# A change to a kernel

A Trainium2 kernel in raw Bass. Each change is traced through the code before it is run; then its result is given, and at the end why.

## The inputs

From the reference program:

~~~python
kernel_name = 'mk_flamingo_gated_d1_seqx_r4_3ae2ac'
~~~

The reference program's inputs, by name, type and shape:

~~~text
x: float32 [8, 512, 256]
ctx_1024: float32 [8, 512, 256]
g_xattn: float32 [1]
g_ffn: float32 [1]
L0_xattn_Wq: float32 [256, 256]
L0_xattn_bq: float32 [256]
L0_xattn_Wk: float32 [256, 256]
L0_xattn_bk: float32 [256]
L0_xattn_Wv: float32 [256, 256]
L0_xattn_bv: float32 [256]
L0_xattn_Wo: float32 [256, 256]
L0_xattn_bo: float32 [256]
L0_ffn_clip_x: float32 [1]
L0_ffn_clip_down: float32 [1]
L0_ffn_w_gate: float32 [704, 256]
L0_ffn_w_up: float32 [704, 256]
L0_ffn_w_down: float32 [256, 704]
~~~

## The kernel

This version passes the check below. Parts that the changes do not touch are left out, as marked.

~~~python
from contextlib import ExitStack
import concourse.bass as bass
from concourse import mybir
F32 = mybir.dt.float32
BF16 = mybir.dt.bfloat16
I16 = mybir.dt.int16
ALU = mybir.AluOpType
ACT = mybir.ActivationFunctionType
AX = mybir.AxisListType
RMAX = bass.bass_isa.ReduceOp.max
P = 128
B, S, D, H = 8, 512, 256, 16
DK = D // H
NC = S // P
DC = D // P
CT = B * P
BANK = 512
# ... lines 18 to 40 left out
def copy_rows(sp, k_stack, q_stack, what, k_copied, q_copied, heads=slice(0, H)):
# ... lines 42 to 45 left out
def bcast_rows(vec, n):
    return vec.rearrange("(a n) -> a n", a=1).to_broadcast([P, n])
# ... lines 48 to 55 left out
class Chain:
    def __init__(self, eng, sem):
        self.eng, self.sem, self.n = eng, sem, 0
    def __call__(self, ins):
        self.n += 1
        ins.then_inc(self.sem, 1)
        self.eng.wait_ge(self.sem, self.n)
KRING = 4
PARTS = 3
NT = NC * B
# ... lines 66 to 71 stand in the diff
    if even is not None:
        sp.dma_start(even[0:HALF], rows(k_stack, 2 * p)).then_inc(loaded, 16)
    if both is not None:
        for j in range(2):
            sp.dma_start(both[j * HALF:(j + 1) * HALF], rows(q_stack, 2 * p + j)).then_inc(loaded, 16)
    if odd is not None:
        sp.dma_start(odd[HALF:P], rows(k_stack, 2 * p + 1)).then_inc(loaded, 16)
def prepare(nc, sem, x, ctx_in, wq, bq, wk, bk, wv, bv, wg, wu, wd, k_stack, q_stack, keep):
    wT, wd_T, w_scale, wd_row = keep["wT"], keep["wd_T"], keep["w_scale"], keep["wd_row"]
    stacked, vpad, xb, cb, drow, drq = (keep[n] for n in ("stacked", "vpad", "xb", "cb", "drow", "drq"))
# ... lines 82 to 84 left out
    with ExitStack() as es:
        def sb(name, shape, dt=F32):
            return es.enter_context(nc.sbuf_tensor(name, shape, dt))
# ... lines 88 to 93 left out
        wq_s = sb("wq_s", [P, DC, D])
        wk_s = sb("wk_s", [P, DC, D])
        wv_s = sb("wv_s", [P, DC, D])
        bv_s = sb("bv_s", [P, D])
        rest = sb("rest", [P, UB, BANK])
        parts = sb("parts", [P, GB, 3, CT], BF16)
        wrow = sb("wrow", [P, 2 * IC, D])
        wrq = sb("wrq", [P, 2 * IC, D], BF16)
        wq_p = sb("wq_p", [P, DC, D])
        wk_p = sb("wk_p", [P, DC, D])
# ... lines 104 to 114 left out
        psT = es.enter_context(nc.psum_tensor("psT", [P, 2, BANK], F32))
        psP = es.enter_context(nc.psum_tensor("psP", [P, PSLOTS, BANK], F32))
        psV = es.enter_context(nc.psum_tensor("psV", [P, 2, BANK], F32))
        s = {n: sem(n) for n in (
            "wk_loaded", "wq_loaded", "b_loaded", "v_w_loaded", "ffn_w_loaded", "v_projected", "v_stored", "id_f", "id_b", "ones_set", "var_ready", "root_ready",
# ... lines 120 to 122 left out
        x_loaded = [sem(f"x_loaded{i}") for i in range(2)]
        c_loaded = [sem(f"c_loaded{i}") for i in range(2)]
# ... lines 125 to 157 left out
        with nc.Block() as block:
            @block.sync
            def _(sp):
                def load_ctx(c):
                    sp.dma_start(cb[:, c % 2], c_v[c]).then_inc(c_loaded[c % 2], 16)
                def load_x(c):
                    sp.dma_start(xb[:, c % 2], x_v[c]).then_inc(x_loaded[c % 2], 16)
# ... lines 165 to 173 left out
                sp.dma_start(bv_s[:], bcast_rows(bv, D)).then_inc(s["v_w_loaded"], 16)
                load_ctx(1)
                load_x(1)
                for i, w in enumerate((wg, wu)):
# ... lines 178 to 183 left out
                for c in range(NC):
# ... lines 185 to 188 left out
                    for g in range(GROUPS):
# ... lines 190 to 200 left out
                        h0 = dc * (H // DC)
                        for r in written:
                            sp.dma_start(stack[c, h0:h0 + H // DC, r * DK:(r + 1) * DK, :].rearrange("h d x -> d h x"),
# ... lines 204 to 207 left out
            def _(pool):
                pool.memset(ones[:], 1.0).then_inc(s["ones_set"], 1)
# ... lines 210 to 212 left out
                pool.memset(keep["zero_w"][:], 0.0).then_inc(s["zeros_set"], 1)
                for u in range(NC * UN):
                    g, n = u // 2, u % 2
                    col = slice(n * BANK, (n + 1) * BANK)
                    pool.wait_ge(s["part2_ready"], u + 1)
                    nc.gpsimd.tensor_tensor(parts[:, g % GB, 2, col], rest[:, u % UB, :], parts[:, g % GB, 1, col],
# ... lines 219 to 223 left out
                pool.memset(vpad.rearrange("p c b (r e d) -> p (c b r) e d", e=3, d=DK)[:, :, 1, :], 0.0
                            ).then_inc(s["v_zeroed"], 1)
            @block.tensor
            def _(pe):
# ... lines 228 to 248 left out
                def project(c, i):
# ... lines 250 to 259 left out
                    for kc in range(DC):
                        last = nc.tensor.matmul(psP[:, u % PSLOTS, :], w_p[:, kc, dc * P:(dc + 1) * P],
                                                aT[:, kc, n * BANK:(n + 1) * BANK],
                                                start=kc == 0, stop=kc == DC - 1)
                    last.then_inc(s["projected"], 1)
                def project_v(v):
                    c, b2 = v // (B // 2), v % (B // 2)
# ... lines 267 to 270 left out
                    for j in range(2):
                        b = 2 * b2 + j
                        for kc in range(DC):
                            last = nc.tensor.matmul(psV[:, v % 2, j * D:(j + 1) * D],
                                                    cT[:, c % 2, kc, b * P:(b + 1) * P], wv_s[:, kc, :],
                                                    start=kc == 0, stop=kc == DC - 1)
# ... lines 277 to 297 left out
                pe.wait_ge(s["ones_set"], 1)
# ... lines 299 to 316 left out
                pe.wait_ge(s["ones_set"], 1)
# ... lines 318 to 322 left out
            def _(act):
# ... lines 324 to 326 left out
                def copy_ctx(k):
# ... lines 328 to 332 left out
                    nc.scalar.activation(cT[:, c % 2, w // 2, (w % 2) * BANK:(w % 2 + 1) * BANK],
                                         psT[:, k % 2, :], ACT.Copy).then_inc(s["c_copied"], 1)
                def store_weights(t):
                    act.wait_ge(s["w_turned"], t + 1)
                    if t < 2 * IC:
                        nc.scalar.activation(
                            wT[:, t // IC, :, (t % IC) * P:(t % IC + 1) * P],
                            psT[:, t % 2, :].bitcast(BF16)[:, 0:2 * P].rearrange("p (c n) -> p c n", n=P),
                            ACT.Copy).then_inc(s["w_stored"], 1)
                    else:
                        nc.scalar.activation(wd_T[:, t - 2 * IC, :], psT[:, t % 2, :].bitcast(BF16)[:, 0:D],
                                             ACT.Copy).then_inc(s["w_stored"], 1)
                def second_part(u):
                    g, n = u // 2, u % 2
                    act.wait_ge(s["rest_ready"], u + 1)
                    nc.scalar.activation(parts[:, g % GB, 1, n * BANK:(n + 1) * BANK], rest[:, u % UB, :],
                                         ACT.Copy).then_inc(s["part2_ready"], 1)
                act.wait_ge(s["ones_set"], 1)
                nc.scalar.activation(warm[:], ones[:, 0:B], ACT.Sqrt).then_inc(s["warmed"], 1)
                def permute(w_p, w_s, loaded):
                    act.wait_ge(s[loaded], 16)
                    nc.scalar.activation(w_p[:].rearrange("p c (e d h) -> p (c e) d h", e=DC, d=DK),
                                         w_s[:].rearrange("p c (e h d) -> p (c e) d h", e=DC, d=DK),
                                         ACT.Copy).then_inc(s["w_permuted"], 1)
# ... lines 357 to 361 left out
                for c in range(NC):
                    for i in range(UN):
# ... lines 364 to 370 left out
                        nc.scalar.activation(parts[:, g % GB, 0, n * BANK:(n + 1) * BANK], psP[:, u % PSLOTS, :],
# ... lines 372 to 388 left out
                nc.scalar.activation(wd_row[:], psT[:, 0, 0:D], ACT.Copy).then_inc(s["w_stored"], 1)
            @block.vector
            def _(dve):
                step = Chain(dve, s["chain"])
                def variance(c):
                    xc = xb[:, c % 2]
                    dve.wait_ge(x_loaded[c % 2], 16 * (c // 2 + 1))
# ... lines 396 to 414 left out
                def copy_x(k):
# ... lines 416 to 419 left out
                    nc.vector.tensor_copy(xT[:, c % 2, w // 2, (w % 2) * BANK:(w % 2 + 1) * BANK],
                                          psT[:, k % 2, :]).then_inc(s["x_copied"], 1)
                def store_v(v):
                    c, b2 = v // (B // 2), v % (B // 2)
# ... lines 424 to 426 left out
                    for j in range(2):
                        last = nc.vector.tensor_tensor(
                            vpad[:, c, 2 * b2 + j, :].rearrange("p (r e d) -> p r e d", e=3, d=DK)[:, :, 0:3:2, :],
                            psV[:, v % 2, j * D:(j + 1) * D].rearrange("p (r e d) -> p r e d", e=2, d=DK),
# ... lines 431 to 469 left out
                for c in range(NC):
                    for i in range(UN):
# ... lines 472 to 477 left out
                        nc.vector.scalar_tensor_tensor(
                            out=rest[:, u % UB, :], in0=psP[:, u % PSLOTS, :], scalar=(bk_s, bq_s)[m][:, dc:dc + 1],
                            in1=parts[:, g % GB, 0, n * BANK:(n + 1) * BANK], op0=ALU.add, op1=ALU.subtract
# ... lines 481 to 496 left out
def maxima(nc, sem, k_stack, q_stack, keep):
    shift, stacked = keep["shift"], keep["stacked"]
    LANES = 2
# ... lines 500 to 503 left out
    COUPLES = H // 2
    with ExitStack() as es:
        def head_tile(name):
            return es.enter_context(nc.sbuf_tensor(name, [P, NC, CT], BF16))
# ... lines 508 to 510 left out
        copies = es.enter_context(nc.sbuf_tensor("copies", [P, RING, COPIED, LANES * S], BF16))
        high = es.enter_context(nc.sbuf_tensor("high", [P, NC, LANES * S], BF16))
        ps = es.enter_context(nc.psum_tensor("ps_max", [P, NC, LANES * S], F32))
        even_loaded, odd_loaded = ([sem(f"{n}{i}") for i in range(2)] for n in ("even_loaded", "odd_loaded"))
        scored, copied, direct, updated, tiles_zeroed, folded = (
            sem(n) for n in ("max_scored", "max_copied", "max_direct", "max_updated", "tiles_zeroed", "max_folded"))
        with nc.Block() as block:
            @block.sync
            def _(sp):
                early = list(EARLY_COPIES)
                for p in range(COUPLES):
                    if p >= 2:
                        sp.wait_ge(scored, 2 * (p - 1) * UNITS)
# ... lines 524 to 531 left out
                sp.wait_ge(scored, (H - 2) * UNITS)
                for h in range(H):
# ... lines 534 to 537 left out
            def _(pe):
                for g in range(H * GROUPS):
# ... lines 540 to 550 left out
                    for kc in range(NC):
                        if g and kc == COPIED:
                            pe.wait_ge(direct, g)
                        elif g:
                            pe.wait_ge(copied, g * COPIED + (kc + 1 - COPIED))
                        for j in range(LANES):
                            b = bp * LANES + j
                            last = nc.tensor.matmul(
                                ps[:, kc, j * S:(j + 1) * S], k_head[:, kc, b * P:(b + 1) * P],
                                q_both[p % 2].rearrange("p c (b q) -> p c b q", q=P)[:, :, b, :], start=True, stop=True)
                        last.then_inc(scored, 1)
            @block.gpsimd
            def _(pool):
                zeros = (k_odd[0], slice(0, HALF)), (k_even[1], slice(HALF, P)), (k_odd[1], slice(0, HALF))
                for n, (tile, rows) in enumerate(zeros):
# ... lines 566 to 569 left out
            def _(act):
                for g in range(H * GROUPS):
                    if g > RING:
                        act.wait_ge(updated, g - RING)
                    for kc in range(COPIED):
                        act.wait_ge(scored, g * NC + (kc + 1))
                        dst = copies[:, g % RING, kc, :] if g else high[:, kc, :]
                        nc.scalar.activation(dst, ps[:, kc, :], ACT.Copy).then_inc(copied, 1)
            @block.vector
            def _(dve):
                for g in range(H * GROUPS):
                    dve.wait_ge(scored, g * NC + NC)
                    if g == 0:
                        nc.vector.tensor_copy(high[:, COPIED, :], ps[:, COPIED, :]).then_inc(direct, 1)
                        continue
                    dve.wait_ge(direct, g)
                    nc.vector.tensor_tensor(high[:, COPIED, :], ps[:, COPIED, :], high[:, COPIED, :], ALU.max
# ... lines 587 to 592 left out
                dve.wait_ge(updated, GROUPS * H - 1)
                dve.wait_ge(direct, GROUPS * H)
                nc.vector.tensor_tensor(shift[:], high[:, :, 0:S], high[:, :, S:2 * S], ALU.max).then_inc(folded, 1)
def store_sums(sp, rows_out, out_s, stored, some=range(B)):
    for b in some:
        rows = slice(32 * (b % (B // 2)), 32 * (b % (B // 2) + 1))
        sp.dma_start(rows_out[:, :, b, :].rearrange("a (r p) q -> p (a r) q", p=32),
                     out_s[rows, :].rearrange("p (r b q) -> p r b q", b=2, q=P)[:, :, b // (B // 2), :]).then_inc(stored, 16)
def attend(nc, sem, k_stack, q_stack, out_parts, ffn_small, x_first, keep):
    vpad, shift, ks, qs, out_s = keep["vpad"], keep["shift"], keep["ks"], keep["qs"], keep["out_s"]
    k_loaded, q_loaded, stored = keep["k_loaded"], keep["q_loaded"], keep["stored"]
    HB = B // 2
    STEPS = NC * H
    ALL = NC * STEPS
    PAIRS = H // 2
    CHUNK = NC * PAIRS
    ALL_PAIRS = NC * CHUNK
    LAG = 10
    RING = 11
    BLOCKS = 2 * B
    QP = P // 2
    SCORES = 3
    BO_STEPS = 5
    BANKS = 4
    BANK_HEADS = H // BANKS
    STORE_AT = 26
    BANK_PAIRS = BANK_HEADS // 2
    GATHER_AT = [LAG - PAIRS + BANK_PAIRS * (j + 1) for j in range(BANKS)]
    Q_STEPS = {STEPS - H + h + 2 * h // 3: h for h in range(H)}
    POOL_BLOCKS = (8, 14, 13, 13, 13, 13, 13, 13)
    END_BLOCKS = 6
    GROUPS = ((0, 1), (2, 3), (4, 5), (6,), (7,))
    def pool_share(p):
        return END_BLOCKS if p >= ALL_PAIRS - PAIRS else POOL_BLOCKS[p % PAIRS]
    def groups(r):
        for group in GROUPS:
            p = r * PAIRS + group[0]
# ... lines 630 to 636 left out
    FIRST_PRESET = 4 * LAG + 4
    def preset(n):
        return n % 4 == 0 and FIRST_PRESET <= n < 4 * ALL_PAIRS
    def shift_at(qc, kc):
        return keep["shift"][:, kc, bass.ds(qc * P, P)].rearrange("p (a q) -> p a q", a=1)
    with ExitStack() as es:
        def sb(name, shape, dt=F32):
            return es.enter_context(nc.sbuf_tensor(name, shape, dt))
        e = sb("e", [P, RING, QP, BLOCKS, 2])
        partial = sb("partial", [P, QP, len(GROUPS) + 1, 2])
# ... lines 647 to 655 stand in the diff
                                       "bo_split"))
        def e_at(p, z0, z1):
            return e[:, p % RING, :, z0:z1, :]
        def by_pairs(vec, n):
            return vec.rearrange("p (q a i) -> p q a i", a=1, i=2).to_broadcast([P, QP, n, 2])
        with nc.Block() as block:
            @block.sync
            def _(sp):
                def chunk(qc, first, last):
                    for i in range(STEPS):
# ... lines 666 to 669 left out
                        sp.wait_ge(scored, qc * (2 * STEPS) + (2 * i + 2))
                        nxt = (i + KRING) % STEPS
                        late = qc * STEPS + i
                        if first and nxt and nxt % H == 0:
                            sp.wait_ge(keep["k_copied"][nxt // H], copied_pieces(0, nxt // H))
                        sp.dma_start(ks[:, nxt % KRING, :], k_stack[nxt // H, nxt % H]
                                     ).then_inc(k_loaded[nxt % KRING], 16)
                        if late in LATE_STEPS:
                            what, half = LATE_STEPS[late]
                            copy_rows(sp, k_stack, q_stack, what, keep["k_copied"], keep["q_copied"],
                                      slice(half * PAIRS, (half + 1) * PAIRS))
# ... lines 681 to 689 left out
                def store(qc, b):
                    if b == 0:
                        sp.wait_ge(gathered, BANKS * (qc + 1))
                    store_sums(sp, out_parts[bass.ds(qc, 1)], out_s, stored, (b,))
                wo, bo, *scalars = ffn_small
                sp.dma_start(out_s[:, 0:D], bcast_rows(bo, D)).then_inc(bo_loaded, 16)
                chunk(0, True, False)
                for qc in range(1, NC - 1):
                    chunk(qc, False, False)
                chunk(NC - 1, False, True)
# ... lines 700 to 711 stand in the diff
                    kc, h = i // H, i % H
                    n = qc * (2 * STEPS) + 2 * i + half
                    bank = ps[n % SCORES]
                    if half == 0:
                        pe.wait_ge(k_loaded[i % KRING], (qc * (STEPS // KRING) + (i // KRING + 1)) * 16)
                        if kc == 0:
                            pe.wait_ge(q_loaded[h], (qc + 1) * 16)
                    if n >= SCORES:
                        pe.wait_ge(exped, n - SCORES + 1)
                    if preset(n):
                        pe.wait_ge(shift_set, (n - FIRST_PRESET) // 4 + 1)
                    else:
                        nc.tensor.matmul(bank[:], minus[:], shift_at(qc, kc).to_broadcast([P, HB, P]),
                                         start=True, stop=False, skip_group_check=True)
                    for j in range(HB):
                        b = half * HB + j
                        last = nc.tensor.matmul(bank[:, j * P:(j + 1) * P], ks[:, i % KRING, b * P:(b + 1) * P],
                                                qs[:, h, b * P:(b + 1) * P], start=False, stop=j == HB - 1,
                                                skip_group_check=True)
                    last.then_inc(scored, 1)
                def times_v(p):
                    pe.wait_ge(pool_scaled, p + 1)
                    pe.wait_ge(dve_scaled, p + 1)
# ... lines 735 to 750 stand in the diff
                    for j in range(CHUNK):
                        for half in range(4):
                            scores(qc, 2 * j + half // 2, half % 2)
                        if LAG <= j < LAG + PAIRS and (j - LAG) % BANK_PAIRS == 0:
                            bank = (j - LAG) // BANK_PAIRS
                            if not first:
                                pe.wait_ge(gathered, BANKS * (qc - 1) + bank + 1)
                            clear(bank)
                        if j >= LAG or not first:
                            times_v(qc * CHUNK + j - LAG)
# ... lines 761 to 774 stand in the diff
                        if p >= RING:
                            act.wait_ge(multiplied, p - RING + 1)
                        for half in range(4):
                            n = 4 * p + half
                            act.wait_ge(scored, n + 1)
                            nc.scalar.activation(
                                e_at(p, half * HB, (half + 1) * HB).rearrange("p q z i -> p z q i"),
                                ps[n % SCORES][:].rearrange("p (z q i) -> p z q i", z=HB, i=2),
                                ACT.Exp, scale=DK ** -0.5).then_inc(exped, 1)
                            if preset(n + SCORES - 1):
                                act.wait_ge(exped, n)
                                nc.scalar.activation(ps[(n - 1) % SCORES][:].rearrange("p (b q) -> p b q", q=P),
                                                     shift_at((p + 1) // CHUNK, (p + 1) % CHUNK // PAIRS).to_broadcast([P, HB, P]),
                                                     ACT.Copy, scale=-1.0).then_inc(shift_set, 1)
                        if j in GATHER_AT and not first:
                            if j == GATHER_AT[0]:
                                if qc >= 2:
                                    act.wait_ge(stored, 16 * B * (qc - 1))
                                else:
                                    act.wait_ge(bo_split, BO_STEPS)
# ... lines 795 to 802 left out
            def _(pool):
                def split_bias():
                    step = Chain(pool, bo_split)
                    left, parts = out_s[:, 0:D], keep["bo_parts"]
                    mid, low = slice(32, 64), slice(64, 96)
                    pool.wait_ge(bo_loaded, 16)
                    step(nc.gpsimd.tensor_copy(parts[:], left[0:96]))
                    nc.gpsimd.tensor_tensor(left[mid], left[mid], parts[mid], ALU.subtract)
                    step(nc.gpsimd.tensor_tensor(left[low], left[low], parts[low], ALU.subtract))
                    nc.gpsimd.tensor_copy(parts[mid], left[mid])
# ... lines 813 to 818 stand in the diff
                    if p % PAIRS == 0:
                        pool.wait_ge(recip_ready, r + 1)
                    share = pool_share(p)
                    part = e_at(p, 0, share)
                    nc.gpsimd.tensor_tensor(part, part, by_pairs(recip[:, r % 2, :], share), ALU.mult
                                            ).then_inc(pool_scaled, 1)
            @block.vector
            def _(dve):
                def scale(p):
                    r = p // PAIRS
                    if p % PAIRS == 0:
                        dve.wait_ge(recip_copied, r + 1)
                    share = pool_share(p)
                    part = e_at(p, share, BLOCKS)
                    nc.vector.tensor_tensor(part, part, by_pairs(recip_v[:, (r % 2) * P:(r % 2 + 1) * P], BLOCKS - share),
                                            ALU.mult).then_inc(dve_scaled, 1)
                def add_up(p, n, k):
                    dve.wait_ge(exped, 4 * (p + n))
# ... lines 837 to 839 left out
                def invert(r, n):
# ... lines 841 to 846 left out
                    if r >= 2:
                        dve.wait_ge(pool_scaled, (r - 1) * PAIRS)
                    nc.vector.reciprocal(recip[:, r % 2, :], summed[:]).then_inc(recip_ready, 1)
                    dve.wait_ge(recip_ready, r + 1)
                    nc.vector.tensor_copy(recip_v[:, (r % 2) * P:(r % 2 + 1) * P], recip[:, r % 2, :]
                                          ).then_inc(recip_copied, 1)
                for r in range(NC * NC):
                    for k, (p, n) in enumerate(groups(r)):
                        if r:
                            if k == 0:
                                dve.wait_ge(sum_done, groups_before(r) + r)
                            if p % PAIRS < PAIRS - 1:
                                for i in range(n):
                                    scale(p + i - PAIRS)
                                if p % PAIRS + n == PAIRS - 1:
                                    scale(p + n - PAIRS)
                        add_up(p, n, k)
# ... lines 864 to 872 stand in the diff
    PAIRS = B // 2
    PAIR_ITEMS = 2 * IC - 1
    ITEMS = NB // 2 * PAIR_ITEMS
    def first_item(n):
        return n // 2 * PAIR_ITEMS + (n % 2) * (IC - 1)
    def items_of(n):
# ... lines 879 to 884 left out
    with ExitStack() as es:
        def sb(name, shape, dt=F32):
            return es.enter_context(nc.sbuf_tensor(name, shape, dt))
# ... lines 888 to 891 left out
        x2 = sb("x2", [P, NT, D])
        xn = sb("xn", [P, NT, D])
        xmax = sb("xmax", [P, NB])
        amax = sb("amax", [P, 4])
        x_scale = sb("x_scale", [P, 3])
        h_scale = sb("h_scale", [P, 3])
        hmax = sb("hmax", [P, NB // 2 * PAIR_ITEMS // 2])
# ... lines 899 to 905 stand in the diff
        x_loaded = keep["x_loaded"]
        written = sem("f_written")
        turning = ExitStack()
        psX = turning.enter_context(nc.psum_tensor("psX", [P, DC, BANK], F32))
        def turn(pe, n, m):
            if n >= NB:
                return
            if n:
                pe.wait_ge(s["rounded"], DC * (n - 1) + m + 1)
            for k in range(TB):
                last = nc.tensor.transpose(psX[:, m, k * P:(k + 1) * P], xn[:, n * TB + k, m * P:(m + 1) * P], ident_f[:])
            last.then_inc(s["xn_turned"], 1)
# ... lines 918 to 924 stand in the diff
            rstd = sb1("rstd4", [P, NT])
            nbias = sb1("nbias", [P, NT])
            spare = sb1("spare", [P, 1])
            SLOTS = 5
            psY = e1.enter_context(nc.psum_tensor("psY", [P, SLOTS, BANK], F32))
            psS = e1.enter_context(nc.psum_tensor("psS", [P, 4, BANK // 4], F32))
            ve, tmp, newton = psS[:, 0, 0:NT], psS[:, 1, 0:NT], psS[:, 2, 0:NT]
            with nc.Block() as block:
                @block.sync
                def _(sp):
                    for c in range(NC):
                        if c:
                            sp.dma_start(x2[:, c * B:(c + 1) * B, :], x_v[c]).then_inc(x_loaded[c], 16)
                        else:
                            store_sums(sp, out_parts[NC - 1:NC], keep["out_s"], keep["stored"])
                        if c == 1:
                            sp.wait_ge(keep["stored"], 16 * B * NC)
                            sp.dma_start(oT[:, NC - 1], out_parts[NC - 1].rearrange("(m p) b q -> p m (b q)", p=P)
# ... lines 943 to 949 stand in the diff
                        t = slice(2 * n, 2 * n + 2)
                        if n % PAIRS == 0:
                            pool.wait_ge(x_loaded[c], 16)
                        pool.wait_ge(s["y_scaled"], n + 1)
                        nc.gpsimd.tensor_tensor(x2[:, t, :], xn[:, t, :], x2[:, t, :] if c else keep["x_first"][:, t, :],
                                                ALU.add).then_inc(s["x2_ready"], 1)
                    pool.wait_ge(s["xmax_ready"], 1)
# ... lines 957 to 979 stand in the diff
                        turn(pe, 0, m)
                    pe.wait_ge(s["y_scaled"], NT // 2)
                    pe.wait_ge(s["xmax_ready"], 1)
                    spin(nc, 3, psY[:, 0, :], wT[:, 0, 0, 0:P], wT[:, 0, 0, 0:BANK])
                @block.scalar
                def _(act):
                    act.wait_ge(keep["small_loaded"], 16 * 5)
                    nc.scalar.activation(tanh_g[:], gates[:, 0:2], ACT.Tanh).then_inc(s["tanh_ready"], 1)
# ... lines 988 to 994 stand in the diff
                    def root_of(c):
                        act.wait_ge(s["var_ready"], c + 1)
                        t = slice(c * B, (c + 1) * B)
                        nc.scalar.activation(root[:, t], ve[:, t], ACT.Sqrt).then_inc(s["root_ready"], 1)
                    def normal(n):
                        act.wait_ge(s["shift_ready"], n // 2 + 1)
# ... lines 1001 to 1004 left out
                    for c in range(NC):
                        for b2 in range(PAIRS):
                            scaled(c * PAIRS + b2)
                            if c and b2 == 1:
# ... lines 1009 to 1017 left out
                def _(dve):
                    step = Chain(dve, s["chain1"])
                    def statistics(n):
                        dve.wait_ge(s["x2_ready"], n + 1)
# ... lines 1022 to 1030 left out
                    def scale_and_shift(c):
# ... lines 1032 to 1040 left out
                        nc.vector.scalar_tensor_tensor(out=nbias[:, t], in0=mv[:, t, 0], scalar=-1.0, in1=newton[:, t],
                                                       op0=ALU.mult, op1=ALU.mult).then_inc(s["shift_ready"], 1)
# ... lines 1043 to 1047 left out
                    for c in range(NC):
                        for b2 in range(PAIRS):
                            statistics(c * PAIRS + b2)
                            if b2 == 1 and c:
                                scale_and_shift(c - 1)
                        variance(c)
                        if c == NC - 1:
                            dve.wait_ge(s["exp_ready"], 1)
# ... lines 1056 to 1061 left out
                    for k in range((NB - 1) * TB, NT):
# ... lines 1063 to 1075 left out
        with ExitStack() as e2:
            xi = e2.enter_context(nc.sbuf_tensor("xi", [P, 2, DC, BANK], I16))
            xqT = e2.enter_context(nc.sbuf_tensor("xqT", [P, 2, DC, BANK], BF16))
            sil = e2.enter_context(nc.sbuf_tensor("sil", [P, SB, BANK], F32))
            up = e2.enter_context(nc.sbuf_tensor("up", [P, 2, BANK], F32))
            ones_row = e2.enter_context(nc.sbuf_tensor("ones_row", [1, P], F32))
            top = e2.enter_context(nc.sbuf_tensor("top", [1, 1], F32))
            psG = e2.enter_context(nc.psum_tensor("psG", [P, GB, BANK], F32))
            psU = e2.enter_context(nc.psum_tensor("psU", [P, UB, BANK], F32))
            turned_max, spread_max = (psX[:, i, :] for i in range(2))
# ... lines 1086 to 1100 left out
            with nc.Block() as block:
                @block.scalar
                def _(act):
                    def rounds(n, m):
# ... lines 1105 to 1109 left out
                        nc.scalar.activation(xi[:, n % 2, m], psX[:, m], ACT.Copy, scale=x_scale[:, 2:3]
# ... lines 1111 to 1113 left out
                    for n in range(NB):
                        for i, k in enumerate(items_of(n)):
# ... lines 1116 to 1121 left out
                            if by_pool(k):
# ... lines 1123 to 1125 left out
                                nc.scalar.activation(up[:, m % 2, :], psU[:, k % UB, :], ACT.Copy,
# ... lines 1127 to 1142 left out
                def _(dve):
# ... lines 1144 to 1149 left out
                    def part_max(part):
                        wait_product(dve, 2 * part + 1)
                        return nc.vector.tensor_reduce(hmax[:, part:part + 1], hs[:, 2 * part:2 * part + 2], AX.XY, ALU.max,
# ... lines 1153 to 1155 left out
                    for n in range(NB):
                        for i, k in enumerate(items_of(n)):
                            j = tile_of(k)
                            if not by_pool(k):
                                dve.wait_ge(s["sil_ready"], k + 1)
                                nc.vector.scalar_tensor_tensor(
                                    out=hs[:, k, :], in0=psU[:, k % UB, :],
# ... lines 1163 to 1178 left out
                def _(pool):
                    pool.memset(ones_row[:], 1.0).then_inc(s["ones_row_set"], 1)
                    for k in range(ITEMS):
                        if by_pool(k):
                            m = counts(k)[1]
                            pool.wait_ge(s["u_ready"], m + 1)
                            nc.gpsimd.tensor_tensor(hs[:, k, :], up[:, m % 2, :], sil[:, k % SB, :],
                                                    ALU.mult).then_inc(s["h_pool"], 1)
                @block.tensor
                def _(pe):
                    spin(nc, 4, psG[:, 1, :], wT[:, 0, 0, 0:P], wT[:, 0, 0, 0:BANK])
                    for n in range(NB):
                        pe.wait_ge(s["xqT_ready"], n + 1)
                        for i, k in enumerate(items_of(n)):
# ... lines 1193 to 1216 left out
                    spin(nc, 12, psX[:, 1, :], wT[:, 0, 0, 0:P], wT[:, 0, 0, 0:BANK])
# ... lines 1218 to 1224 left out
        turning.close()
        with ExitStack() as e3:
            RING = 2 * PAIR_ITEMS
            hq = e3.enter_context(nc.sbuf_tensor("hq", [P, RING, BANK], BF16))
            hi = e3.enter_context(nc.sbuf_tensor("hi", [P, PAIR_ITEMS, BANK], I16))
# ... lines 1230 to 1234 left out
            psD = e3.enter_context(nc.psum_tensor("psD", [P, 4, 2 * BANK], F32))
            with nc.Block() as block:
                @block.scalar
                def _(act):
                    for n in range(NB):
                        if n >= 2:
                            act.wait_ge(s["hq_ready"], n - 1)
                        for a, z in halves(n):
                            nc.scalar.activation(hi[:, in_ring(a, z, PAIR_ITEMS)], hs[:, a:z], ACT.Copy,
                                                 scale=h_scale[:, 2:3]).then_inc(s["h_rounded"], 1)
                @block.vector
                def _(dve):
# ... lines 1247 to 1251 left out
                    def scaled(n, half):
# ... lines 1253 to 1255 left out
                        nc.vector.tensor_tensor(
                            xn[:, t, :], psD[:, n % 4, half * BANK:(half + 1) * BANK].rearrange("p (t d) -> p t d", d=D),
                            row[:].rearrange("p (a d) -> p a d", a=1).to_broadcast([P, HALF, D]), ALU.mult
# ... lines 1259 to 1281 left out
                def _(pe):
                    spin(nc, 6, psD[:, 3, 0:BANK], wd_T[:, 0, 0:P], wd_T[:, 0:2, :])
                    for n in range(NB):
# ... lines 1285 to 1287 left out
                        for t in range(TB):
                            for j in range(IC - 1):
                                k = (halves(n)[0][0] + j) % RING
                                nc.tensor.matmul(psD[:, n % 4, t * D:(t + 1) * D], hq[:, k, t * P:(t + 1) * P],
# ... lines 1292 to 1294 left out
                            last = nc.tensor.matmul(psD[:, n % 4, t * D:(t + 1) * D], hq[rows, k, t * P:(t + 1) * P],
# ... lines 1296 to 1306 left out
def flamingo_block(nc, x, ctx_in, g_x, g_f, wq, bq, wk, bk, wv, bv, wo, bo, clip_x, clip_d, wg, wu, wd, out):
    k_stack = nc.dram_tensor("k_stack", [NC, H, P, CT], BF16, kind="Internal").ap()
    q_stack = nc.dram_tensor("q_stack", [NC, H, P, CT], BF16, kind="Internal").ap()
    out_parts = nc.dram_tensor("out_parts", [NC, D, B, P], F32, kind="Internal").ap()
    with ExitStack() as ctx:
        def sem(name):
            return ctx.enter_context(nc.semaphore(name))
        def sb(name, shape, dt):
            return ctx.enter_context(nc.sbuf_tensor(name, shape, dt))
        V_LEN = (H // 2) * 3 * DK
        sizes = (("qs", H * CT // 2), ("vpad", NC * B * V_LEN), ("ks", KRING * CT // 2), ("out_s", 4 * BANK))
        arena = sb("arena", [P, NT // TB * IC * BANK], F32)
# ... lines 1319 to 1322 left out
        assert at <= NT // TB * IC * BANK
        tokens = piece["qs"].rearrange("p (m i b d) -> p m i b d", m=2, i=2, d=D)
        keep = {
            "wT": sb("wT", [P, 2, DC, IC * P], BF16),
            "wd_T": sb("wd_T", [P, IC, D], BF16),
            "w_scale": sb("w_scale", [P, 2 * IC + DC], F32),
            "wd_row": sb("wd_row", [P, D], F32),
# ... lines 1330 to 1335 stand in the diff
            "out_s": piece["out_s"],
            "xb": tokens[:, 0], "cb": tokens[:, 1],
            "drow": piece["out_s"][:, 0:DC * I].rearrange("p (c n) -> p c n", n=I),
            "drq": piece["ks"].bitcast(BF16)[:, 0:DC * I].rearrange("p (c n) -> p c n", n=I),
            "oT": piece["qs"].rearrange("p (c m x) -> p c m x", c=NC, m=DC),
            "k_first": piece["qs"][:, 0:B * D].bitcast(BF16).rearrange("p (c x) -> p c x", c=NC),
            "q_first": piece["qs"][:, 2 * B * D:3 * B * D].bitcast(BF16).rearrange("p (c x) -> p c x", c=NC),
            "hs": arena[:].rearrange("p (k x) -> p k x", x=BANK),
            "k_loaded": [sem(f"k_loaded{i}") for i in range(KRING)],
            "q_loaded": [sem(f"q_loaded{h}") for h in range(H)],
            "o_loaded": [sem(f"o_loaded{c}") for c in range(NC)],
            "small_loaded": sem("small_loaded"),
            "x_first": piece["ks"].rearrange("p (b d) -> p b d", d=D),
            "x_loaded": [sem(f"x_again{c}") for c in range(NC)],
            "stored": sem("stored"),
        }
        with ExitStack() as att:
            keep["shift"] = att.enter_context(nc.sbuf_tensor("shift", [P, NC, S], BF16))
            keep["minus"] = att.enter_context(nc.sbuf_tensor("minus", [P, P], BF16))
            keep["zero_w"] = att.enter_context(nc.sbuf_tensor("zero_w", [P, P], BF16))
            keep["stacked"] = [sem(f"stacked{i}") for i in range(GB)]
            keep["first_loaded"] = sem("first_loaded")
            keep["k_copied"] = [sem(f"k_copied{c}") for c in range(NC)]
            keep["q_copied"] = [sem(f"q_copied{c}") for c in range(NC)]
            prepare(nc, sem, x, ctx_in, wq, bq, wk, bk, wv, bv, wg, wu, wd, k_stack, q_stack, keep)
            maxima(nc, sem, k_stack, q_stack, keep)
            attend(nc, sem, k_stack, q_stack, out_parts, (wo, bo, g_x, g_f, clip_x, clip_d),
                   x[:, 0:P, :].rearrange("b p d -> p b d"), keep)
        ffn(nc, sem, x, out_parts, out, keep)
_INS = ["x", "ctx_1024", "g_xattn", "g_ffn", "L0_xattn_Wq", "L0_xattn_bq", "L0_xattn_Wk", "L0_xattn_bk",
        "L0_xattn_Wv", "L0_xattn_bv", "L0_xattn_Wo", "L0_xattn_bo", "L0_ffn_clip_x", "L0_ffn_clip_down",
        "L0_ffn_w_gate", "L0_ffn_w_up", "L0_ffn_w_down"]
def kernel(**inputs):
    import numpy as _np
    import concourse.bacc as _bacc
# ... lines 1371 to 1374 left out
    for name in _INS:
        a = _np.ascontiguousarray(inputs[name])
        arrays[f"in_{name}_dram"] = a
        args.append(nc.dram_tensor(f"in_{name}_dram", a.shape, _mybir.dt.from_np(a.dtype), kind="ExternalInput").ap())
    out = nc.dram_tensor("out_dram", (B, S, D), F32, kind="ExternalOutput").ap()
# ... lines 1380 to 1382 left out
~~~

## The check

Each version is built for the chip and then run in the instruction-level simulator with its race detector on. The run must end, and the outputs must be finite and agree with the reference within bounds. A version can fail by a data race, a semaphore race, a deadlock, NaN or inf, wrong values, a read of memory that it has not written, or a refusal by the build. The simulator fills memory that was never written with NaN and refuses most reads of bytes that still belong to an earlier tile.

## Change 1, to the kernel above

~~~diff
--- before.py
+++ after.py
@@ -66,6 +66,7 @@
 TB = 4
 GB = 3
 HALF = P // 2
+EARLY_ITEMS = 4
 def load_pair(sp, p, k_stack, q_stack, even, odd, both, loaded):
     def rows(stack, h):
         return stack[:, h, 0:HALF, :].rearrange("c p x -> p c x")
@@ -647,9 +648,12 @@
         summed = sb("summed", [P, P])
         recip = sb("recip", [P, 2, P])
         minus, zero_w = keep["minus"], keep["zero_w"]
-        ps = [es.enter_context(nc.psum_tensor(f"ps_att{i}", [P, BANK], F32)) for i in range(SCORES)]
-        recip_v = es.enter_context(nc.psum_tensor("recip_v", [P, BANK], F32))
-        acc = es.enter_context(nc.psum_tensor("acc", [P, 4 * BANK], F32))
+        def bank(name):
+            return es.enter_context(nc.psum_tensor(name, [P, BANK], F32))
+        acc = [bank("acc0"), bank("acc1")]
+        ps = [bank(f"ps_att{i}") for i in range(SCORES)]
+        recip_v = bank("recip_v")
+        acc += [bank("acc2"), bank("acc3")]
         (scored, exped, sum_done, recip_ready, recip_copied, pool_scaled, dve_scaled, multiplied,
          gathered, shift_set, bo_loaded, bo_split) = (sem(n) for n in ("scored", "exped", "sum_done", "recip_ready",
                                        "recip_copied", "pool_scaled", "dve_scaled", "multiplied", "gathered", "shift_set", "bo_loaded",
@@ -700,12 +704,13 @@
                 sp.dma_start(keep["wo_s"][:], wo.rearrange("(c p) n -> p c n", p=P)).then_inc(keep["small_loaded"], 16)
                 for j, g in enumerate(scalars):
                     sp.dma_start(keep["gates"][:, j:j + 1], bcast_rows(g, 1)).then_inc(keep["small_loaded"], 16)
-                sp.wait_ge(scored, 2 * ALL)
-                sp.dma_start(keep["x_first"], x_first).then_inc(keep["x_loaded"][0], 16)
                 for c in range(NC - 1):
+                    sp.wait_ge(scored, 2 * (ALL - H + H // NC * (c + 1)))
                     sp.wait_ge(stored, 16 * B * (c + 1))
                     sp.dma_start(keep["oT"][:, c], out_parts[c].rearrange("(m p) b q -> p m (b q)", p=P)
                                  ).then_inc(keep["o_loaded"][c], 16)
+                sp.wait_ge(scored, 2 * ALL)
+                sp.dma_start(keep["x_first"], x_first).then_inc(keep["x_loaded"][0], 16)
             @block.tensor
             def _(pe):
                 def scores(qc, i, half):
@@ -735,16 +740,16 @@
                     kc, pair = p % CHUNK // PAIRS, p % PAIRS
                     for odd in range(2):
                         for b in range(B):
-                            col = (pair * 2 + b // HB) * P
+                            col = (pair % BANK_PAIRS * 2 + b // HB) * P
                             grp = 32 * (b % HB)
                             v_col = pair * 3 * DK + DK * odd
                             z = odd * B + b
-                            last = nc.tensor.matmul(acc[grp:grp + 32, col:col + P], vpad[:, kc, b, v_col:v_col + 32],
+                            last = nc.tensor.matmul(acc[pair // BANK_PAIRS][grp:grp + 32, col:col + P], vpad[:, kc, b, v_col:v_col + 32],
                                                     e_at(p, z, z + 1), start=False, stop=False,
                                                     skip_group_check=True)
                     last.then_inc(multiplied, 1)
                 def clear(j):
-                    nc.tensor.matmul(acc[:, j * BANK:(j + 1) * BANK], zero_w[:],
+                    nc.tensor.matmul(acc[j][:], zero_w[:],
                                      zero_w[:, 0:1].to_broadcast([P, BANK]), start=True, stop=False,
                                      skip_group_check=True)
                 def chunk(qc, first):
@@ -761,14 +766,23 @@
                 chunk(0, True)
                 for qc in range(1, NC):
                     chunk(qc, False)
-                for p in range(ALL_PAIRS - LAG, ALL_PAIRS):
+                pe.wait_ge(keep["ones_set"], 1)
+                pe.wait_ge(bo_split, BO_STEPS)
+                pe.wait_ge(keep["small_loaded"], 16 * 5)
+                pe.wait_ge(exped, 4 * ALL_PAIRS)
+                pe.wait_ge(keep["o_loaded"][0], 16)
+                for n, p in enumerate(range(ALL_PAIRS - LAG, ALL_PAIRS)):
+                    if n < SCORES:
+                        project_item(nc, n, ps[n], keep)
                     times_v(p)
+                pe.wait_ge(dve_scaled, ALL_PAIRS)
+                project_item(nc, SCORES, recip_v, keep)
             @block.scalar
             def _(act):
                 def gather(qc, j):
                     act.wait_ge(multiplied, (qc + 1) * CHUNK - PAIRS + BANK_PAIRS * (j + 1))
                     part = slice(j * BANK, (j + 1) * BANK)
-                    nc.scalar.activation(out_s[:, part], acc[:, part], ACT.Copy).then_inc(gathered, 1)
+                    nc.scalar.activation(out_s[:, part], acc[j][:], ACT.Copy).then_inc(gathered, 1)
                 def chunk(qc, first):
                     for j in range(CHUNK):
                         p = qc * CHUNK + j
@@ -813,6 +827,7 @@
                     step(nc.gpsimd.tensor_copy(parts[low], left[low]))
                     step(nc.gpsimd.tensor_tensor(left[low], left[low], parts[low], ALU.subtract))
                     step(nc.gpsimd.tensor_copy(parts[low], left[low]))
+                pool.memset(keep["ones_w"][:], 1.0 / 32).then_inc(keep["ones_set"], 1)
                 split_bias()
                 for p in range(ALL_PAIRS):
                     r = p // PAIRS
@@ -864,9 +879,20 @@
                     invert(r, len(list(groups(r))))
                 for p in range(ALL_PAIRS - PAIRS, ALL_PAIRS):
                     scale(p)
+def project_item(nc, n, bank, keep):
+    ones_w, bo_parts, oT, wo_s = keep["ones_w"], keep["bo_parts"], keep["oT"], keep["wo_s"]
+    c, b2 = n // (B // 2), n % (B // 2)
+    nc.tensor.matmul(bank[:], ones_w[:], bo_parts[:].rearrange("p (a d) -> p a d", a=1).to_broadcast([PARTS * 32, 2, D]),
+                     start=True, stop=False, skip_group_check=True)
+    for j in range(2):
+        b = 2 * b2 + j
+        for m in range(DC):
+            last = nc.tensor.matmul(bank[:, j * D:(j + 1) * D], oT[:, c, m, b * P:(b + 1) * P], wo_s[:, m, :],
+                                    start=False, stop=m == DC - 1, skip_group_check=True)
+    last.then_inc(keep["y_ready"], 1)
 def ffn(nc, sem, x, out_parts, out, keep):
     wT, wd_T, w_scale, wd_row = keep["wT"], keep["wd_T"], keep["w_scale"], keep["wd_row"]
-    wo_s, bo_parts, gates, oT, hs = keep["wo_s"], keep["bo_parts"], keep["gates"], keep["oT"], keep["hs"]
+    gates, oT, hs = keep["gates"], keep["oT"], keep["hs"]
     x_v = x.rearrange("b (c p) d -> c p b d", p=P)
     o_v = out.rearrange("b (c p) d -> c p b d", p=P)
     NB = NT // TB
@@ -899,7 +925,7 @@
         gscale = sb("gscale", [P, 2 * IC])
         row = sb("row", [P, D])
         s = {n: sem("f_" + n) for n in (
-            "exp_ready", "tanh_ready", "ones_set", "y_scaled", "y_ready", "x2_ready", "shift_ready",
+            "exp_ready", "tanh_ready", "y_scaled", "x2_ready", "shift_ready",
             "xn_ready", "var_ready", "root_ready", "xmax_ready", "xmax_all", "rounded", "xn_turned",
             "xqT_ready", "gu_ready", "sil_ready", "u_ready", "h_dve", "h_pool", "hmax_ready", "hmax_turned", "top_ready", "ones_row_set", "id_f", "hmax_all", "h_rounded",
             "hq_ready", "down_ready", "down_used", "sum_ready", "chain1", "chain2")}
@@ -918,7 +944,6 @@
         with ExitStack() as e1:
             def sb1(name, shape, dt=F32):
                 return e1.enter_context(nc.sbuf_tensor(name, shape, dt))
-            ones_w = sb1("ones_w", [PARTS * 32, P], BF16)
             stats = sb1("stats4", [P, NT, 6])
             mv = sb1("mv4", [P, NT, 2])
             root = sb1("root4", [P, NT])
@@ -943,7 +968,6 @@
                                          ).then_inc(keep["o_loaded"][NC - 1], 16)
                 @block.gpsimd
                 def _(pool):
-                    pool.memset(ones_w[:], 1.0 / 32).then_inc(s["ones_set"], 1)
                     add_identity(pool, ident_f[:], 1.0, s["id_f"])
                     for n in range(NT // 2):
                         c = n // PAIRS
@@ -957,23 +981,13 @@
                     nc.gpsimd.partition_all_reduce(amax[:, 1:2], amax[:, 0:1], P, RMAX).then_inc(s["xmax_all"], 1)
                 @block.tensor
                 def _(pe):
-                    pe.wait_ge(s["ones_set"], 1)
-                    pe.wait_ge(keep["small_loaded"], 16 * 5)
-                    for n in range(NT // 2):
-                        c, b2 = n // PAIRS, n % PAIRS
+                    for n in range(EARLY_ITEMS, NT // 2):
+                        c = n // PAIRS
                         if n >= SLOTS:
                             pe.wait_ge(s["y_scaled"], n - SLOTS + 1)
-                        nc.tensor.matmul(psY[:, n % SLOTS, :], ones_w[:], bo_parts[:].rearrange("p (a d) -> p a d", a=1)
-                                         .to_broadcast([PARTS * 32, 2, D]), start=True, stop=False, skip_group_check=True)
-                        if b2 == 0:
+                        if n % PAIRS == 0:
                             pe.wait_ge(keep["o_loaded"][c], 16)
-                        for j in range(2):
-                            b = 2 * b2 + j
-                            for m in range(DC):
-                                last = nc.tensor.matmul(psY[:, n % SLOTS, j * D:(j + 1) * D],
-                                                        oT[:, c, m, b * P:(b + 1) * P], wo_s[:, m, :], start=False,
-                                                        stop=m == DC - 1, skip_group_check=True)
-                        last.then_inc(s["y_ready"], 1)
+                        project_item(nc, n, psY[:, n % SLOTS, :], keep)
                     pe.wait_ge(s["id_f"], 2)
                     pe.wait_ge(s["xn_ready"], 1)
                     for m in range(DC):
@@ -988,7 +1002,7 @@
                     nc.scalar.activation(minus_exp[:], gates[:, 2:4], ACT.Exp, scale=-1.0).then_inc(s["exp_ready"], 1)
                     act.wait_ge(s["tanh_ready"], 1)
                     def scaled(n):
-                        act.wait_ge(s["y_ready"], n + 1)
+                        act.wait_ge(keep["y_ready"], n + 1)
                         nc.scalar.activation(xn[:, 2 * n:2 * n + 2, :],
                                              psY[:, n % SLOTS, :].rearrange("p (a d) -> p a d", a=2), ACT.Copy,
                                              scale=tanh_g[:, 0:1]).then_inc(s["y_scaled"], 1)
@@ -1330,6 +1344,9 @@
             "wo_s": sb("wo_s", [P, DC, D], F32),
             "bo_parts": sb("bo_parts", [PARTS * 32, D], BF16),
             "gates": sb("gates", [P, 4], F32),
+            "ones_w": sb("ones_w", [PARTS * 32, P], BF16),
+            "ones_set": sem("ones_w_set"),
+            "y_ready": sem("y_ready"),
             "vpad": piece["vpad"].rearrange("p (c b n) -> p c b n", b=B, n=V_LEN),
             "ks": piece["ks"].bitcast(BF16).rearrange("p (k x) -> p k x", k=KRING),
             "qs": piece["qs"].bitcast(BF16).rearrange("p (h x) -> p h x", h=H),
~~~

### Trace

**Step 1. The diff in order.**
- `EARLY_ITEMS = 4` is a new constant.
- PSUM in `attend` becomes eight one-bank tensors: acc0, acc1, ps_att0..2, recip_v, acc2, acc3.
- SP: the `oT` loads for c = 0..2 move ahead of `x_first`, each with its own `scored` wait.
- `times_v`, `clear` and `gather` index a list of banks.
- PE tail: five waits, three `project_item` calls among the last `times_v`, and a fourth into `recip_v` behind a sixth wait, on `dve_scaled`.
- Pool: `ones_w` memset with `ones_set`.
- `project_item` is new; `ffn` drops `ones_w`, `ones_set`, its own `y_ready` and items 0..3.
- ACT in `ffn` waits on `keep["y_ready"]`.
- `keep` gains `ones_w`, `ones_set`, `y_ready`.

**Step 2. Do the early results land where `ffn` reads them?** ACT reads `psY[:, n % SLOTS, :]` for n = 0..3. In `attend` the order gives acc0=0, acc1=1, ps=2,3,4, recip_v=5, acc2=6, acc3=7. In `ffn`, `psX` takes two banks first (0,1), `psY` takes five (2..6), `psS` takes bank 7. Slots 0..3 are banks 2,3,4,5, the very banks of ps[0], ps[1], ps[2] and recip_v. This takes the allocator to hand out banks in order from a freed stack. Between the two blocks the printed code writes only slot 4 (n=4, bank 6), psX and psS. Item 5 returns to slot 0 and waits `y_scaled` ≥ 1; item 8 takes slot 3 and waits for 4. The closing `spin` into slot 0 waits `y_scaled` ≥ 16.

**Step 3. Accumulator indices.** BANK_PAIRS = 2. Pair 0: acc[0], columns 0 and 128. Pair 1: 256 and 384. Pair 7: acc[3], 256 and 384, ending at 512. The old flat column for pair 7 was 14*128 = 1792 = 3*512+256, so the mapping is the same. `clear(j)` and `gather` use acc[j] whole. The local `bank` variables in `scores` and `chunk` shadow the helper harmlessly.

**Step 4. Does the early `oT` load overwrite queries in use?** `qs` has 8192 words, 512 per head; `oT[:, c]` is 2048 words, so heads 4c..4c+3. ALL = 256. For c=0 the wait is 2*(256-16+4) = 488. Last use of head 3 is qc=3, i=51, half 1: n = 384+103 = 487, and its completion makes `scored` 488. For c=1: 496, head 7 (i=55, n=495). For c=2: 504, head 11. Later scores read only higher heads. The increments are on the matmuls, which the Trainium skill's TensorE page says complete in program order, so the count covers all earlier reads. `x_first` overlays `ks` and still waits 512. The DRAM side waits `stored` ≥ 128(c+1); a later chunk's stores wait for its gathers, and those wait for the earlier total, so counts do not mix.

**Step 5. Can the PE tail hang?** `exped` ≥ 512 needs ACT to finish p=127, which needs `multiplied` ≥ 117, that is `times_v(116)`. The loop at qc=3, j=31 has already issued `times_v(117)`, giving 118. All scores are issued by then. `o_loaded[0]` needs SP past scored 488 and stored 128, neither depending on the tail. `small_loaded` 80 is one load of wo and four scalars, issued ahead of the oT loads. `bo_split` reaches 5 early. The tail `times_v` then needs only the scales, which come from DVE and Pool on `exped` and their own counts. Nothing waits back on the tail before it is released.

**Step 6. PSUM conflicts.** ps[0..2]: ACT's last exp read is covered by `exped` ≥ 512; its last preset, n=508, is written after exp 506 and lies before exp 507 on ACT's queue. recip_v: DVE reads it in `scale`; 120 scales in the loop and 8 at the end make 128, and PE waits `dve_scaled` ≥ 128 before item 3. The final gathers read acc banks, separate from banks 2..5. `start=True` in `project_item` clears only its own bank's bits, as the PSUM page states for the zero region.

**Step 7. Is `bo_parts` whole at `bo_split` = 5?** Steps: copy, subtract low, copy low, subtract low, copy low: five. The copy to `parts[mid]` has no increment, but it stands before step 3. Could PE read mid early? Pool is FIFO per core, and the GPSIMD page has an instruction complete only when all eight cores are done, even idle ones sending a dummy request; each core reaches step 3 after its share of the mid copy. That closes the mid part. `ones_w` has its own memset increment and PE waits for it.

**Step 8. Semaphores.** `y_ready` gets increments 1..4 in `attend` and 5..16 in `ffn`, all from PE in order; ACT waits n+1. `ffn` starts at n=4, c=1, and waits `o_loaded[1]`; `o_loaded[0]` was awaited earlier. Two names leave `s` and two enter `keep`, so the count stands.

**Step 9. SBUF.** `ones_w` adds 256 bytes outside e1. With IC = 6 (24576 words, the arena's exact need; IC's line is not printed): arena 98304, wT 6144, wd_T 3072, w_scale 56, wd_row 1024, wo_s 2048, bo_parts 512, gates 16, ones_w 256: 111432. In `attend`: shift 4096, minus and zero_w 512, e 90112, partial 3072, summed 512, recip 1024: 210760 of about 212,800, which fits. In e3: x2 and xn 65536, hq 22528, hi 11264, row 1024, small tiles about 210: about 211990, plus an identity of 512 if it is fp32 [P,P]: about 212500. That leaves some hundreds of bytes before padding and unseen lines; 256 bytes may matter, but nothing printed overflows.

**Step 10. Operands.** `project_item` holds the same matmuls as the removed lines: bf16 K=96 with the bias, then fp32 over `oT`, 512 fp32 columns in one bank. The dtypes and shapes are unchanged.

**Step 11. Weighing.** No printed line gives a fault. The riskiest access is ACT's read of `psY` slots 0..3 written under other tensor names; the allocation order of step 2 and `act.wait_ge(keep["y_ready"], n + 1)` close it. The remaining doubt is the tight space in e3 and unseen allocations. The forecast is a pass.

Verdict before the run: it passes the check (chance of passing: 80 in 100).

### Result

The version read memory that it had not written, or went out of bounds.

~~~text
RuntimeError: Attempt to read data for psum tensor psY (id: 14) accessed memory that's potentially conflicting with
  - ps_att0 (line 652, 
~~~

## Trying a fix

The message, cut after "(line 652, ", says that a read through `psY` (id 14) touched bytes that still belong to `ps_att0`. In `attend`, `project_item(nc, n, ps[n], keep)` writes items 0 to 2 through `ps_att0` to `ps_att2`, and item 3 through `recip_v`. In `ffn`, `psY` is a new tensor and its loop starts at `EARLY_ITEMS`, so nothing writes slots 0 to 3 through it before `scaled(0)` reads slot 0. The equal banks and `y_ready` order the access but give the new tensor no written bytes. The `range(EARLY_ITEMS, NT // 2)` line exposes this.

The repair here carries one `psY` across both functions. It cannot open earlier, because `ps_max` takes all eight banks. Opening `psX` and `psY` after `maxima` keeps the bank order and lets `ffn` free them in stack order.

~~~diff
--- before.py
+++ after.py
@@ -649,10 +649,9 @@
         recip = sb("recip", [P, 2, P])
         minus, zero_w = keep["minus"], keep["zero_w"]
-        def bank(name):
-            return es.enter_context(nc.psum_tensor(name, [P, BANK], F32))
-        acc = [bank("acc0"), bank("acc1")]
-        ps = [bank(f"ps_att{i}") for i in range(SCORES)]
-        recip_v = bank("recip_v")
-        acc += [bank("acc2"), bank("acc3")]
+        psX, psY = keep["psX"], keep["psY"]
+        ps = [psY[:, i, :] for i in range(SCORES)]
+        recip_v = psY[:, SCORES, :]
+        acc3 = es.enter_context(nc.psum_tensor("acc3", [P, BANK], F32))
+        acc = [psX[:, 0, :], psX[:, 1, :], psY[:, EARLY_ITEMS, :], acc3]
         (scored, exped, sum_done, recip_ready, recip_copied, pool_scaled, dve_scaled, multiplied,
          gathered, shift_set, bo_loaded, bo_split) = (sem(n) for n in ("scored", "exped", "sum_done", "recip_ready",
@@ -932,6 +931,5 @@
         x_loaded = keep["x_loaded"]
         written = sem("f_written")
-        turning = ExitStack()
-        psX = turning.enter_context(nc.psum_tensor("psX", [P, DC, BANK], F32))
+        turning, psX = keep["turning"], keep["psX"]
         def turn(pe, n, m):
             if n >= NB:
@@ -951,6 +949,7 @@
             nbias = sb1("nbias", [P, NT])
             spare = sb1("spare", [P, 1])
-            SLOTS = 5
-            psY = e1.enter_context(nc.psum_tensor("psY", [P, SLOTS, BANK], F32))
+            SLOTS = EARLY_ITEMS + 1
+            e1.callback(keep["projecting"].close)
+            psY = keep["psY"]
             psS = e1.enter_context(nc.psum_tensor("psS", [P, 4, BANK // 4], F32))
             ve, tmp, newton = psS[:, 0, 0:NT], psS[:, 1, 0:NT], psS[:, 2, 0:NT]
@@ -1377,4 +1376,8 @@
             prepare(nc, sem, x, ctx_in, wq, bq, wk, bk, wv, bv, wg, wu, wd, k_stack, q_stack, keep)
             maxima(nc, sem, k_stack, q_stack, keep)
+            keep["turning"], keep["projecting"] = ExitStack(), ExitStack()
+            keep["psX"] = keep["turning"].enter_context(nc.psum_tensor("psX", [P, DC, BANK], F32))
+            keep["psY"] = keep["projecting"].enter_context(
+                nc.psum_tensor("psY", [P, EARLY_ITEMS + 1, BANK], F32))
             attend(nc, sem, k_stack, q_stack, out_parts, (wo, bo, g_x, g_f, clip_x, clip_d),
                    x[:, 0:P, :].rearrange("b p d -> p b d"), keep)
~~~

Slots 0 to 3 are now written and read through the same `psY`, so the refused read has written bytes of its own tensor. The banks still total eight: two, five and `acc3`, whose bank `psS` takes later. In PSUM, `psS`, `psY` and `psX` close in stack order. The new risk is that `att` frees its SBUF tensors while these two stay open, which needs separate stacks per memory. Slices replacing whole tensors and the tight SBUF total weigh less. Chance of passing: 82 in 100.

The patched version passed the check.

The run confirms that one `psY`, open from `attend` to `ffn`, is accepted, and so is closing `att` while `psX` and `psY` stay open; the patched version was not run on a chip. The patch cures the ownership fault, adds no wait and keeps all four early projections. The `psX` hunks serve the bank order and freeing in stack order; no run tested them alone.

## Why change 1 failed

The rule that decides the case is in the check's own text: most reads of bytes that still belong to an earlier tile are refused, even when the address is the intended one and a semaphore orders the read. Before the change, `ffn` wrote all 16 items through the `psY` that it then read, so no result crossed from one tensor to another.

A chip would likely have read the right sums from the failing version (not run). If the allocator fills banks in order, the banks are the same, and `y_ready` orders the read after the matmuls. On that order the repair keeps the same bank numbers, the same matmuls and the same waits, so the patched program does the same on a chip and only the check's objection is removed; what it adds is that the handover no longer rests on two allocations coinciding.

The trace in hindsight. Step 2 reached the very place and asked the wrong question. It matched bank numbers, "Slots 0..3 are banks 2,3,4,5, the very banks of ps[0], ps[1], ps[2] and recip_v", and took equal addresses for a legal handover. Step 11 then named "ACT's read of `psY` slots 0..3 written under other tensor names" as the riskiest access and closed it with the allocation order and the semaphore wait, which give address and order but not ownership. The check's sentence about bytes that "still belong to an earlier tile", set beside the fresh `psum_tensor("psY", ...)` in `ffn`, would have shown the refusal before the run.

The recounts in steps 4 and 5 hold. So does step 7: `parts[mid]` and `parts[low]` both span 32 partitions, so counted from the operand's start the same cores serve both, in order. The space doubt of step 9 did not stop the build, and the patched version passed with the same SBUF tensors.

To carry over. When a change lets one phase write a result in PSUM or SBUF that a later phase reads there, check that both use the same tensor, or views of it, kept open across the phases. Equal bank numbers and a semaphore do not satisfy a checker that tracks which tensor owns the bytes.
